# A change to a kernel

A Trainium2 kernel in Tile for eight cores. Each change is traced through the code before it is run; then its result is given, and at the end why.

## The inputs

From the reference program:

~~~python
kernel_name = 'mk_flamingo_gated_d1_seqx_r4_5b9086'
~~~

The reference program's inputs, by name, type and shape, before any split over the cores:

~~~text
x: bfloat16 [4, 512, 256]
ctx_1024: bfloat16 [4, 512, 256]
g_xattn: bfloat16 [1]
g_ffn: bfloat16 [1]
L0_xattn_Wq: bfloat16 [256, 256]
L0_xattn_bq: bfloat16 [256]
L0_xattn_Wk: bfloat16 [256, 256]
L0_xattn_bk: bfloat16 [256]
L0_xattn_Wv: bfloat16 [256, 256]
L0_xattn_bv: bfloat16 [256]
L0_xattn_Wo: bfloat16 [256, 256]
L0_xattn_bo: bfloat16 [256]
L0_ffn_q_node_w: bfloat16 [15, 256]
L0_ffn_q_node_b: bfloat16 [15]
L0_ffn_q_w1: bfloat16 [16, 256, 64]
L0_ffn_q_b1: bfloat16 [16, 64]
L0_ffn_q_w2: bfloat16 [16, 64, 256]
L0_ffn_q_b2: bfloat16 [16, 256]
L0_ffn_k_node_w: bfloat16 [15, 256]
L0_ffn_k_node_b: bfloat16 [15]
L0_ffn_k_w1: bfloat16 [16, 256, 64]
L0_ffn_k_b1: bfloat16 [16, 64]
L0_ffn_k_w2: bfloat16 [16, 64, 256]
L0_ffn_k_b2: bfloat16 [16, 256]
L0_ffn_v_node_w: bfloat16 [15, 256]
L0_ffn_v_node_b: bfloat16 [15]
L0_ffn_v_w1: bfloat16 [16, 256, 64]
L0_ffn_v_b1: bfloat16 [16, 64]
L0_ffn_v_w2: bfloat16 [16, 64, 256]
L0_ffn_v_b2: bfloat16 [16, 256]
~~~

## The kernel

This version passes the check below.

~~~python
from contextlib import ExitStack
import ml_dtypes
import numpy as np
import concourse.bass as bass
from concourse import mybir
from concourse.kernels.custom_comms.operand import DstId, get_peer_info, remote_transfer
from concourse.libnrt import PhysicalAddress, logical_to_physical_core_id
F32 = mybir.dt.float32
F16 = mybir.dt.float16
BF = mybir.dt.bfloat16
ACT = mybir.ActivationFunctionType
ALU = mybir.AluOpType
AX = mybir.AxisListType
BIG = 2.0**100
SHIFT = -16 * float(np.log(2.0))
NODE_POS = {"k": 0, "v": 32, "q": 64}
def input_shard_spec():
    b = ("core_a", "core_b")
    return {"x": (b, None, None), "ctx_1024": (b, None, None)}
def _tree_matrix():
    rows = np.zeros((16, 16), np.float32)
    for leaf in range(16):
        node = leaf + 15
        rights = 0
        while node > 0:
            parent = (node - 1) // 2
            right = node == 2 * parent + 2
            rows[parent, leaf] = 1.0 if right else -1.0
            rights += int(right)
            node = parent
        rows[15, leaf] = -rights
    return rows
def kernel(tc, ins, outs):
    nc = tc.nc
    out = outs[0]
    PE, V, S, G, SP = nc.tensor, nc.vector, nc.scalar, nc.gpsimd, nc.sync
    tree = _tree_matrix()
    bf = ml_dtypes.bfloat16
    def u16(m):
        return np.ascontiguousarray(m).view(np.uint16).reshape(128, -1)
    rm = np.zeros((128, 2), np.float32)
    for h in range(8):
        rm[16 * h : 16 * h + 16, h % 2] = 1.0
    c1 = np.concatenate([u16(np.eye(128).astype(bf)), u16(np.eye(128, dtype=np.float16)), u16(rm)], axis=1)
    c_1 = nc.inline_tensor(c1.view(bf), name="c_1")
    pl = np.zeros((128, 96), np.float16)
    nb = np.zeros((128, 2), bf)
    pm = np.zeros((96, 1024), bf)
    for n in NODE_POS.values():
        pl[n : n + 16, n : n + 16] = tree
        pl[n + 15, n + 16] = 1.0
        nb[n + 15] = 1.0
        pm[n : n + 16] = np.repeat(np.eye(16), 64, axis=1) * -BIG
    future = [np.arange(128)[:, None] > 2 * np.arange(64)[None, :] + p for p in range(2)]
    fm = (np.concatenate(future, axis=1) * -BIG).astype(bf)
    c2 = np.concatenate([u16(fm), u16(pl), u16(nb), u16(np.eye(128, dtype=np.float32))], axis=1)
    c_2 = nc.inline_tensor(c2.view(bf), name="c_2")
    c_pm = nc.inline_tensor(pm, name="c_pm")
    mk = np.zeros((2, 128, 256), np.float32)
    for p in range(2):
        mk[p] = np.where(np.arange(256)[None, :] <= 2 * np.arange(128)[:, None] + p, 0.0, -1e30)
    c_mask = nc.inline_tensor(mk, name="c_mask")
    with (
        tc.sbuf_pool(name="w", bufs=1) as W,
        tc.sbuf_pool(name="wk", bufs=2) as WK,
        tc.psum_pool(name="ps", bufs=3) as PS,
        tc.psum_pool(name="po", bufs=1) as PO,
    ):
        idle = W.tile([128, 512], BF, name="idle")
        warm = W.tile([128, 2], F32, name="warm")
        V.memset(warm[:], 0.0)
        V.memset(idle[:], 0.0)
        obank = PO.tile([128, 512], F32, name="obank")
        o_acc = obank[:, 0:272].rearrange("p (h d) -> p h d", h=16)
        V.memset(obank[:, 272:512], 0.0)
        par = V.snap(V.partition_id() % 2)
        kvpeer = W.tile([128, 2, 2, 256], F16, name="kvpeer")
        every = W.tile([128, 2, 8, 256], BF, name="every")
        def sb(shape, dt, name, src=None):
            t = W.tile(shape, dt, name=name)
            if src is not None:
                SP.dma_start(out=t[:], in_=src)
            return t
        wraw = {}
        def loadw(n, eng=SP):
            wraw[n] = W.tile([128, 2, 256], BF, name=n + "_raw")
            eng.dma_start(out=wraw[n][:], in_=ins["L0_xattn_" + n].rearrange("(t p) d -> p t d", p=128))
        S.activation(warm[:, 0:1], warm[:, 1:2], ACT.Exp)
        x2 = W.tile([128, 2, 512], BF, name="x2")
        S.dma_start(out=x2[:], in_=ins["x"][0].rearrange("(t q two) d -> q t (two d)", t=2, two=2))
        cs1 = sb([128, 260], BF, "cs1", c_1[:, :])
        idbf = cs1[:, 0:128]
        id16 = cs1[:, 128:256].bitcast(F16)
        rowm = cs1[:, 256:260].bitcast(F32)
        loadw("Wk")
        ctx_sb = W.tile([128, 4, 256], BF, name="ctx_sb")
        cv = ins["ctx_1024"][0].rearrange("(t p) d -> p t d", p=128)
        SP.dma_start(out=ctx_sb[:, 0:2], in_=cv[:, 0:2])
        loadw("Wq", S)
        bcb = W.tile([128, 4], BF, name="bcb")
        G.dma_start(out=bcb[:, 0:2], in_=ins["L0_xattn_bq"].rearrange("(t p) -> p t", p=128))
        G.dma_start(out=bcb[:, 2:4], in_=ins["L0_xattn_bk"].rearrange("(t p) -> p t", p=128))
        cs2 = sb([128, 482], BF, "cs2", c_2[:, :])
        pleaf = cs2[0:96, 128:224].bitcast(F16)
        nbc = cs2[0:96, 224:225]
        id32 = cs2[:, 226:482].bitcast(F32)
        loadw("Wv")
        SP.dma_start(out=ctx_sb[:, 2:4], in_=cv[:, 2:4])
        x_sb = W.tile([128, 2, 256], BF, name="x_sb")
        future = W.tile([128, 64], BF, name="future")
        nw_raw = W.tile([96, 256], BF, name="nw_raw")
        V.memset(nw_raw[:], 0.0)
        b2_s = W.tile([96, 3, 256], BF, name="b2_s")
        V.memset(b2_s[:], 0.0)
        V.memset(every[:, 0], 0.0)
        V.memset(every[:, 1, 0:4], 0.0)
        for r in range(4, 8, 2):
            S.copy(every[:, 1, r : r + 2], idle.rearrange("p (r d) -> p r d", r=2))
        w1, w2, w1raw = {}, {}, {}
        def load1(n):
            w1raw[n] = sb([128, 16, 128], BF, "w1r" + n, ins[f"L0_ffn_{n}_w1"].rearrange("l (p e) h -> p l (e h)", e=2))
            w1[n] = W.tile([128, 2, 16, 64], BF, name="w1" + n)
        def load2(n):
            w2[n] = sb([128, 8, 256], BF, "w2" + n, ins[f"L0_ffn_{n}_w2"].rearrange("(m l) h o -> (l h) m o", l=2))
        def loadb(i, n):
            o = NODE_POS[n]
            SP.dma_start(out=pm_s[o + 16 : o + 17, :], in_=ins[f"L0_ffn_{n}_b1"].rearrange("l h -> (l h)").unsqueeze(0))
            SP.dma_start(out=b2_s[o : o + 16, i, :], in_=ins[f"L0_ffn_{n}_b2"][:, :])
        pm_s = sb([96, 1024], BF, "pm_s", c_pm[:, :])
        bvb = sb([128, 256], BF, "bvb", ins["L0_xattn_bv"][:].unsqueeze(0).to_broadcast([128, 256]))
        gg = W.tile([128, 2], BF, name="gg")
        SP.dma_start(out=gg[:, 0:1], in_=ins["g_xattn"][:].unsqueeze(0).to_broadcast([128, 1]))
        loadw("Wo")
        bob = sb([128, 256], BF, "bob", ins["L0_xattn_bo"][:].unsqueeze(0).to_broadcast([128, 256]))
        load1("k")
        for n, o in NODE_POS.items():
            SP.dma_start(out=nw_raw[o : o + 15, :], in_=ins[f"L0_ffn_{n}_node_w"][:, :])
        for i, n in enumerate(NODE_POS):
            loadb(i, n)
        load2("k")
        for n, o in NODE_POS.items():
            SP.dma_start(out=nbc[o : o + 15, :], in_=ins[f"L0_ffn_{n}_node_b"][:].unsqueeze(1))
        load1("v")
        load2("v")
        load1("q")
        load2("q")
        SP.dma_start(out=gg[:, 1:2], in_=ins["g_ffn"][:].unsqueeze(0).to_broadcast([128, 1]))
        phalf = W.tile([128, 1], F32, name="phalf")
        G.memset(phalf[:], -0.5)
        shift = W.tile([128, 1], F32, name="shift")
        G.memset(shift[:], SHIFT)
        PT = [W.tile([128, 2 * t + 2, 16, 128], BF, name=f"PT{t}") for t in range(2)]
        for t in range(2):
            G.memset(PT[t][:, 2 * t + 1, :, 0:64], 0.0)
        V16 = W.tile([128, 4, 16, 17], F16, name="V16")
        nsel = W.tile([96, 2, 3, 128], F16, name="nsel")
        def ps(dt=F32, n=512):
            return PS.tile([128, n], dt, tag="m", name="m")
        def fill(n, w=128):
            for _ in range(n):
                PE.matmul(obank[:, 272 : 272 + w], lhsT=idle[:, 0:128], rhs=idle[:, 0:w], start=False, stop=True, skip_group_check=True)
        wT = {}
        def transw(n, copy):
            p = ps(BF, 1024)
            for dc in range(2):
                for oc in range(2):
                    PE.transpose(p[:, dc * 256 + oc * 128 : dc * 256 + (oc + 1) * 128], wraw[n][:, oc, dc * 128 : (dc + 1) * 128], idbf[:])
            wT[n] = W.tile([128, 2, 256], BF, name=n + "_T")
            copy(wT[n][:], p[:, 0:512].rearrange("p (a b) -> p a b", a=2))
        def layernorm(src, dst, t):
            st = WK.tile([128, 6], F32, name="st")
            ag = WK.tile([128, 2], F32, name="ag")
            rs = WK.tile([128, 1], F32, name="rs")
            V.bn_stats(st[:], src[:, t, :])
            V.bn_aggr(ag[:], st[:])
            V.tensor_scalar(rs[:], ag[:, 1:2], 1e-5, None, op0=ALU.add)
            G.tensor_tensor(rs[:], rs[:], phalf[:], op=ALU.pow)
            return lambda: V.tensor_scalar(dst[:, t, :], src[:, t, :], ag[:, 0:1], rs[:, 0:1], op0=ALU.subtract, op1=ALU.mult)
        xn = W.tile([128, 2, 256], F16, name="xn")
        xst = W.tile([128, 2, 6], F32, name="xst")
        xag = W.tile([128, 2, 2], F32, name="xag")
        xrs = W.tile([128, 2], F32, name="xrs")
        bcol = W.tile([128, 4], F32, name="bcol")
        bqm = W.tile([128, 2, 2], F32, name="bqm")
        xnT = W.tile([128, 2, 256], F16, name="xnT")
        Q32 = W.tile([128, 2, 2, 256], F16, name="Q32")
        ctxT = W.tile([128, 2, 512], BF, name="ctxT")
        KT = W.tile([128, 2, 512], F16, name="KT")
        tg = W.tile([128, 2], F32, name="tg")
        xb = W.tile([128, 2, 256], F32, name="xb")
        tgbo = W.tile([128, 256], F32, name="tgbo")
        nbn = W.tile([96, 1], F32, name="nbn")
        def arrange(n, half):
            ls = slice(8 * half, 8 * half + 8)
            G.tensor_copy(w1[n][:, :, ls], w1raw[n][:, ls].rearrange("p l (e h) -> p e l h", e=2))
        def x_stats(t):
            V.bn_stats(xst[:, t], x2[:, t, bass.ds(par * 256, 256)])
            V.bn_aggr(xag[:, t], xst[:, t])
        def x_scale(t):
            V.tensor_scalar(xrs[:, t : t + 1], xag[:, t, 1:2], 1e-5, None, op0=ALU.add)
            G.tensor_tensor(xrs[:, t : t + 1], xrs[:, t : t + 1], phalf[:], op=ALU.pow)
        def x_norm(t):
            x_stats(t)
            x_scale(t)
        def x_apply(t):
            xt = x2[:, t, bass.ds(par * 256, 256)]
            V.tensor_scalar(xn[:, t, :], xt, xag[:, t, 0:1], xrs[:, t : t + 1], op0=ALU.subtract, op1=ALU.mult)
        def ctx_transpose(half):
            hs = slice(half * 256, half * 256 + 256)
            p = ps(BF, 1024)
            for dc in range(2):
                for t in range(2):
                    PE.transpose(p[:, dc * 256 + t * 128 : dc * 256 + (t + 1) * 128], ctx_sb[:, 2 * half + t, dc * 128 : (dc + 1) * 128], idbf[:])
            V.tensor_copy(ctxT[:, :, hs], p[:, 0:512].rearrange("p (a b) -> p a b", a=2))
        def keys(half, gs, on_act=False):
            hs = slice(half * 256, half * 256 + 256)
            for g in gs:
                p = ps()
                for dc in range(2):
                    PE.matmul(p[:, 0:256], lhsT=wT["Wk"][:, dc, g * 128 : (g + 1) * 128], rhs=ctxT[:, dc, hs], start=dc == 0, stop=dc == 1)
                if not on_act:
                    V.tensor_scalar(KT[:, g, hs], p[:, 0:256], bcol[:, 2 + g : 3 + g], None, op0=ALU.add)
                else:
                    S.activation(KT[:, g, hs], p[:, 0:256], ACT.Identity, bias=bcol[:, 2 + g : 3 + g])
        def qtrans(t):
            ts = slice(t * 128, (t + 1) * 128)
            p = ps(F16, 1024)
            for dc in range(2):
                PE.transpose(p[:, dc * 128 : (dc + 1) * 128], xn[:, t, dc * 128 : (dc + 1) * 128], id16[:])
            V.tensor_copy(xnT[:, :, ts], p[:, 0:256].rearrange("p (a b) -> p a b", a=2))
        def queries(t, g, on_act=()):
            ts = slice(t * 128, (t + 1) * 128)
            p = ps()
            for dc in range(2):
                PE.matmul(p[:, 0:128], lhsT=wT["Wq"][:, dc, g * 128 : (g + 1) * 128], rhs=xnT[:, dc, ts], start=dc == 0, stop=dc == 1)
            for hh in range(2):
                if hh in on_act:
                    S.activation(Q32[:, g, hh, ts], p[:, 0:128], ACT.Identity, bias=bqm[:, hh, g : g + 1], scale=rowm[:, hh : hh + 1])
                else:
                    V.tensor_scalar(Q32[:, g, hh, ts], p[:, 0:128], bcol[:, g : g + 1], rowm[:, hh : hh + 1], op0=ALU.add, op1=ALU.mult)
        def vals(kbs):
            for kb in kbs:
                p = ps()
                for dc in range(2):
                    PE.matmul(p[:, 0:256], lhsT=ctxT[:, dc, kb * 128 : (kb + 1) * 128], rhs=wT["Wv"][:, dc, :], start=dc == 0, stop=dc == 1)
                V.tensor_tensor(V16[:, kb, :, 0:16], p[:, 0:256].rearrange("p (h d) -> p h d", h=16), bvb[:].rearrange("p (h d) -> p h d", h=16), op=ALU.add)
        idx = {"k": 0, "v": 1, "q": 2}
        O16 = W.tile([128, 2, 256], F16, name="O16")
        x1 = W.tile([128, 2, 256], F32, name="x1")
        z = W.tile([128, 2, 256], F32, name="z")
        zh = W.tile([128, 2, 2, 128], F16, name="zh")
        zl = W.tile([128, 2, 2, 128], F16, name="zl")
        sel = W.tile([96, 2, 128], F16, name="sel")
        nwT = W.tile([128, 2, 96], BF, name="nwT")
        def node_weights():
            p = ps(BF, 1024)
            nwv = nw_raw.rearrange("n (p e) -> n e p", e=2)
            for e in range(2):
                PE.transpose(p[:, e * 96 : (e + 1) * 96], nwv[:, e, :], idbf[0:96, 0:96])
            V.tensor_copy(nwT[:], p[:, 0:192].rearrange("p (a b) -> p a b", a=2))
        def heads(j):
            r, g, hh = j // 4, j // 2 % 2, j % 2
            return 8 * g + 2 * r + hh
        keep = W.tile([128, 64], BF, name="keep")
        def drop_future(a):
            dst = PT[1][:, 3, 8 * a : 8 * a + 8, 64:128]
            V.tensor_tensor(dst, dst, keep[:].unsqueeze(1).to_broadcast([128, 8, 64]), op=ALU.min)
        def score(t, kb, a, ST):
            q0 = 128 * t if kb < 2 * t + 1 else 128 * t + 64
            w = 128 * (t + 1) - q0
            diag = kb >= 2 * t and kb < 3
            s = ST.tile([128, 1024], F32, tag="st", name="st")
            halves = s.rearrange("p (i x) -> p i x", i=2)[:, :, 0 : 4 * w].rearrange("p i (h q) -> p i h q", h=4)
            for i in range(2 if diag else 0):
                PE.matmul(halves[:, i, :, 0:64], lhsT=idbf[:], rhs=future[:].unsqueeze(1).to_broadcast([128, 4, 64]), start=True, stop=False, skip_group_check=True)
            for g in range(2):
                for i in range(2):
                    r = 2 * a + i
                    rs = slice(32 * r, 32 * r + 32)
                    c0 = i * 512 + g * 2 * w
                    PE.matmul(s[:, c0 : c0 + 2 * w], lhsT=KT[rs, g, kb * 128 : (kb + 1) * 128], rhs=Q32[rs, g, :, q0 : q0 + w], start=not diag, stop=True, skip_group_check=diag)
            dst = PT[t][:, kb, 8 * a : 8 * a + 8, 128 - w : 128]
            S.activation(dst.rearrange("p (i h) q -> p i h q", i=2), halves, ACT.Exp, bias=shift[:, 0:1], scale=0.25)
        rcs = W.tile([128, 2, 16], F32, name="rcs")
        def normalize(t, o):
            V.reciprocal(rcs[:, t], o[:, :, 16])
            V.tensor_tensor(O16[:, t, :].rearrange("p (h d) -> p h d", h=16), o[:, :, 0:16], rcs[:, t].unsqueeze(2).to_broadcast([128, 16, 16]), op=ALU.mult)
        flag = W.tile([1, 1], mybir.dt.int32, name="flag")
        def guard():
            ge = WK.tile([128, 32], F32, name="ge")
            rv = rcs.rearrange("p t h -> p (t h)")
            V.tensor_scalar(ge[:], rv, 2.0**-110, None, op0=ALU.is_ge)
            V.scalar_tensor_tensor(ge[:], rv, 2.0**100, ge[:], op0=ALU.is_le, op1=ALU.mult)
            ok = WK.tile([128, 2], F32, name="ok")
            G.memset(ok[:, 1:2], 1.0)
            V.tensor_reduce(ok[:, 0:1], ge[:], axis=AX.X, op=ALU.min)
            yield
            p = ps()
            PE.matmul(p[0:1, 0:1], lhsT=ok[:, 0:1], rhs=ok[:, 1:2], start=True, stop=True)
            V.tensor_copy(flag[:], p[0:1, 0:1])
            yield
        def attend_with_max():
            masks = W.tile([128, 2, 256], F32, name="masks")
            S.dma_start(out=masks[:], in_=c_mask.rearrange("two q k -> q two k"))
            mask = W.tile([128, 256], F32, name="mask")
            V.tensor_copy(mask[:], masks[:, bass.ds(par, 1)].rearrange("q o k -> q (o k)"))
            quad = W.tile([128, 4], F32, name="quad")
            V.memset(quad[:], 0.0)
            for r in range(4):
                V.memset(quad[32 * r : 32 * r + 32, r : r + 1], 1.0)
            with tc.For_i(0, 16) as h:
                g, r, hh = h // 8, h % 8 // 2, h % 2
                qh = WK.tile([128, 256], F16, name="qh")
                qv = Q32.rearrange("p g h q -> p (g h) q")
                V.tensor_copy(qh[:], qv[:, bass.ds(g * 2 + hh, 1)].rearrange("p o q -> p (o q)"))
                m = WK.tile([128, 1], F32, name="mh")
                V.tensor_copy(m[:], quad[:, bass.ds(r, 1)])
                V.tensor_scalar(qh[:], qh[:], m[:, 0:1], None, op0=ALU.mult)
                kh = WK.tile([128, 512], F16, name="kh")
                V.tensor_copy(kh[:], KT[:, bass.ds(g, 1)].rearrange("p o k -> p (o k)"))
                vh = WK.tile([128, 4, 17], F16, name="vh")
                V.tensor_copy(vh[:], V16[:, :, bass.ds(h, 1)].rearrange("p k o d -> p k (o d)"))
                for t in range(2):
                    nk = 256 * (t + 1)
                    p = ps()
                    PE.matmul(p[:, 0:nk], lhsT=qh[:, t * 128 : (t + 1) * 128], rhs=kh[:, 0:nk], start=True, stop=True)
                    s = WK.tile([128, 512], F32, name="s")
                    if t:
                        V.tensor_copy(s[:, 0:256], p[:, 0:256])
                    V.tensor_tensor(s[:, nk - 256 : nk], p[:, nk - 256 : nk], mask[:], op=ALU.add)
                    mx = WK.tile([128, 1], F32, name="mx")
                    V.tensor_reduce(mx[:], s[:, 0:nk], axis=AX.X, op=ALU.max, negate=True)
                    nmx = WK.tile([128, 1], F32, name="nmx")
                    V.tensor_scalar(nmx[:], mx[:], 0.25, None, op0=ALU.mult)
                    P = WK.tile([128, 512], F16, name="P")
                    S.activation(P[:, 0:nk], s[:, 0:nk], ACT.Exp, bias=nmx[:, 0:1], scale=0.25)
                    pt = ps(F16, 1024)
                    for kb in range(nk // 128):
                        PE.transpose(pt[:, kb * 128 : (kb + 1) * 128], P[:, kb * 128 : (kb + 1) * 128], id16[:])
                    Pt = WK.tile([128, 512], F16, name="Pt")
                    S.copy(Pt[:, 0:nk], pt[:, 0:nk])
                    o = o_acc
                    for kb in range(nk // 128):
                        PE.matmul(o[:, 0, :], lhsT=Pt[:, kb * 128 : (kb + 1) * 128], rhs=vh[:, kb, :], start=kb == 0, stop=kb == nk // 128 - 1)
                    rc = WK.tile([128, 1], F32, name="rc")
                    V.reciprocal(rc[:], o[:, 0, 16:17])
                    V.tensor_scalar(O16[:, t, bass.ds(h * 16, 16)], o[:, 0, 0:16], rc[:, 0:1], None, op0=ALU.mult)
        def values(t, order):
            o = o_acc
            for n, kb in enumerate(order):
                for j in range(16):
                    PE.matmul(o[:, heads(j), :], lhsT=PT[t][:, kb, j, :], rhs=V16[:, kb, heads(j), :], start=n == 0 and j == 0, stop=n == len(order) - 1 and j == 15, skip_group_check=True)
                    if j % 8 == 7:
                        yield
            normalize(t, o)
            yield
        def project(t):
            yield 3
            OT = WK.tile([128, 2, 128], F16, name="OT")
            p = ps(F16, 1024)
            for dc in range(2):
                PE.transpose(p[:, dc * 128 : (dc + 1) * 128], O16[:, t, dc * 128 : (dc + 1) * 128], id16[:])
            V.tensor_copy(OT[:], p[:, 0:256].rearrange("p (a b) -> p a b", a=2))
            yield 2
            p = ps()
            for dc in range(2):
                PE.matmul(p[:, 0:256], lhsT=OT[:, dc, :], rhs=wT["Wo"][:, dc, :], start=dc == 0, stop=dc == 1)
            V.scalar_tensor_tensor(x1[:, t, :], p[:, 0:256], tg[:, 0:1], xb[:, t, :], op0=ALU.mult, op1=ALU.add)
            apply = layernorm(x1, z, t)
            yield 9
            apply()
            yield 0
            zv = z[:, t, :].rearrange("n (p e) -> n e p", e=2)
            p = ps()
            for e in range(2):
                PE.transpose(p[:, e * 128 : (e + 1) * 128], zv[:, e, :], id32[:])
            pz = p[:, 0:256].rearrange("p (a b) -> p a b", a=2)
            V.tensor_copy(zh[:, t], pz)
            V.tensor_tensor(zl[:, t], pz, zh[:, t], op=ALU.subtract)
            yield 3
            p = ps()
            for e in range(2):
                PE.matmul(p[0:96, 0:128], lhsT=nwT[:, e, :], rhs=zh[:, t, e, :], start=e == 0, stop=False)
            yield 2
            for e in range(2):
                PE.matmul(p[0:96, 0:128], lhsT=nwT[:, e, :], rhs=zl[:, t, e, :], start=False, stop=e == 1)
            bits = WK.tile([96, 128], F16, name="bits")
            V.tensor_scalar(bits[:], p[0:96, 0:128], nbn[:, 0:1], None, op0=ALU.is_ge)
            yield 2
            p = ps()
            PE.matmul(p[0:96, 0:128], lhsT=pleaf[:], rhs=bits[:], start=True, stop=True)
            for n, o in NODE_POS.items():
                V.tensor_scalar(nsel[o : o + 32, t, idx[n], :], p[o : o + 32, 0:128], 0.0, None, op0=ALU.not_equal)
            V.tensor_scalar(sel[:, t, :], p[0:96, 0:128], 0.0, None, op0=ALU.is_equal)
        KV2 = [W.tile([128, 2, 256], F16, name=f"KV2_{t}") for t in range(2)]
        Q2 = W.tile([128, 2, 2, 128], F16, name="Q2")
        evac = [0]
        done = set()
        def relu(dst, src, on_act=False):
            evac[0] += 1
            if evac[0] % 2 and not on_act:
                V.tensor_scalar(dst, src, 0.0, None, op0=ALU.max)
            else:
                S.activation(dst, src, ACT.Relu)
        hpool = []
        def hidden_mm(n, t, half, mm, p):
            m = 4 * half + mm
            sl = p[:, mm * 128 : (mm + 1) * 128]
            for e in range(2):
                PE.matmul(sl, lhsT=w1[n][:, e, 2 * m : 2 * m + 2, :].rearrange("p l h -> p (l h)"), rhs=zh[:, t, e, :], start=e == 0, stop=False)
            PE.matmul(sl, lhsT=pm_s[:, m * 128 : (m + 1) * 128], rhs=nsel[:, t, idx[n], :], start=False, stop=True)
        held = []
        def hidden(n, t, hT, hold=False):
            for half in range(2):
                p = ps() if (n, t, half) == ("k", 0, 0) else hpool[0].tile([128, 512], F32, tag="h", name="h")
                if hold:
                    held.append(p)
                for mm in range(4):
                    hidden_mm(n, t, half, mm, p)
                    if mm == 3 and not hold:
                        relu(hT[:, 4 * half : 4 * half + 4, :], p.rearrange("p (a b) -> p a b", a=4), t == 0 and n != "q")
                    yield
            if hold:
                for half in range(2):
                    relu(hT[:, 4 * half : 4 * half + 4, :], held[half].rearrange("p (a b) -> p a b", a=4), True)
            done.add(("h", n, t))
        def leaves(n, t, hT):
            i = idx[n]
            p = ps()
            if n == "v":
                for m in range(8):
                    PE.matmul(p[:, 0:256], lhsT=hT[:, m, :], rhs=w2[n][:, m, :], start=m == 0, stop=False)
                    if m % 2:
                        yield
                PE.matmul(p[:, 0:256], lhsT=sel[:, t, :], rhs=b2_s[:, i, :], start=False, stop=True)
                V.tensor_copy(KV2[t][:, 1, :], p[:, 0:256])
            else:
                for oc in range(2):
                    sl = p[:, oc * 128 : (oc + 1) * 128]
                    for m in range(8):
                        PE.matmul(sl, lhsT=w2[n][:, m, oc * 128 : (oc + 1) * 128], rhs=hT[:, m, :], start=m == 0, stop=False)
                        if m % 4 == 3:
                            yield
                    PE.matmul(sl, lhsT=b2_s[:, i, oc * 128 : (oc + 1) * 128], rhs=sel[:, t, :], start=False, stop=True)
                if n == "k":
                    V.tensor_copy(KV2[t][:, 0, :], p[:, 0:256])
                else:
                    V.tensor_copy(Q2[:, t], p[:, 0:256].rearrange("p (a b) -> p a b", a=2))
            done.add((n, t))
        def hidden_again(n, t, hT):
            with tc.For_i(0, 8) as m:
                wc = WK.tile([128, 2, 128], BF, name="wc")
                V.tensor_copy(wc[:], w1[n][:, :, bass.ds(2 * m, 2), :].rearrange("p e l h -> p e (l h)"))
                pc = WK.tile([96, 128], BF, name="pc")
                V.tensor_copy(pc[:], pm_s[:, bass.ds(m * 128, 128)])
                p = ps()
                for e in range(2):
                    PE.matmul(p[:, 0:128], lhsT=wc[:, e, :], rhs=zh[:, t, e, :], start=e == 0, stop=False)
                PE.matmul(p[:, 0:128], lhsT=pc[:], rhs=nsel[:, t, idx[n], :], start=False, stop=True)
                V.tensor_scalar(hT[:, bass.ds(m, 1), :].rearrange("p o q -> p (o q)"), p[:, 0:128], 0.0, None, op0=ALU.max)
        def held_again():
            with tc.For_i(0, 4) as mm:
                for half in range(2):
                    m = 4 * half + mm
                    wc = WK.tile([128, 2, 128], BF, name="wc")
                    V.tensor_copy(wc[:], w1["q"][:, :, bass.ds(2 * m, 2), :].rearrange("p e l h -> p e (l h)"))
                    pc = WK.tile([96, 128], BF, name="pc")
                    V.tensor_copy(pc[:], pm_s[:, bass.ds(m * 128, 128)])
                    p = ps()
                    for e in range(2):
                        PE.matmul(p[:, 0:128], lhsT=wc[:, e, :], rhs=zh[:, 0, e, :], start=e == 0, stop=False)
                    PE.matmul(p[:, 0:128], lhsT=pc[:], rhs=nsel[:, 0, idx["q"], :], start=False, stop=True)
                    V.tensor_copy(held[half][:, bass.ds(mm * 128, 128)], p[:, 0:128])
        def key_leaves_again(hT):
            acc = W.tile([128, 256], F32, name="acc")
            p = ps()
            for oc in range(2):
                PE.matmul(p[:, oc * 128 : (oc + 1) * 128], lhsT=b2_s[:, 0, oc * 128 : (oc + 1) * 128], rhs=sel[:, 0, :], start=True, stop=True)
            V.tensor_copy(acc[:], p[:, 0:256])
            with tc.For_i(0, 8) as m:
                wc = WK.tile([128, 256], BF, name="wc2")
                V.tensor_copy(wc[:], w2["k"][:, bass.ds(m, 1), :].rearrange("p o c -> p (o c)"))
                hc = WK.tile([128, 128], F16, name="hc")
                V.tensor_copy(hc[:], hT[:, bass.ds(m, 1), :].rearrange("p o q -> p (o q)"))
                p = ps()
                for oc in range(2):
                    PE.matmul(p[:, oc * 128 : (oc + 1) * 128], lhsT=wc[:, oc * 128 : (oc + 1) * 128], rhs=hc[:], start=True, stop=True)
                V.tensor_tensor(acc[:], acc[:], p[:, 0:256], op=ALU.add)
            V.tensor_copy(KV2[0][:, 0, :], acc[:])
        pend = [None]
        def second():
            if pend[0] is not None and next(pend[0], "end") == "end":
                pend[0] = None
        def pipeline(work, flush=True, early=False):
            for n, t, hT in work:
                hold = (n, t) == ("q", 0)
                g = hidden(n, t, hT, hold)
                for c in range(8):
                    next(g)
                    if c == 7 and not hold:
                        next(g, None)
                    yield
                    for _ in range(0 if hold else 2 if c >= 4 else 5 if early and c == 3 else 0):
                        if pend[0] is not None:
                            second()
                            yield
                if hold:
                    next(g, None)
                while pend[0] is not None:
                    second()
                    yield
                pend[0] = leaves(n, t, hT)
            while flush and pend[0] is not None:
                second()
                yield
        def new_hT():
            return WK.tile([128, 8, 128], F16, name="hT", bufs=6)
        def merge(main, side):
            for n in side:
                for _ in range(n):
                    next(main, None)
            for _ in main:
                pass
        fin = W.tile([128, 2, 256], BF, name="fin")
        hctx = ExitStack()
        with ExitStack() as comm:
            def engines(arm, rank, to):
                a, b = (PhysicalAddress.from_phys(logical_to_physical_core_id(arm.logical - arm.logical % 8 + r, arm.node_id_4, trn_type="TRN2")) for r in (rank, to))
                return get_peer_info(a, b).peer_dma_mask
            def send(to, sem, src, dst_of, own=None):
                for arm in tc.SwitchCoreId([mybir.EngineType.Pool], n=128):
                    rank = arm.logical % 8
                    base = arm.logical - rank
                    peer = PhysicalAddress.from_phys(logical_to_physical_core_id(base + to(rank), arm.node_id_4, trn_type="TRN2"))
                    info = get_peer_info(arm.pa, peer)
                    dst = dst_of(rank)
                    part = src
                    if own and rank == 0:
                        part, dst = src[:, 0:own], dst[:, 0:own]
                    cc.remote_dma_fused(
                        [remote_transfer(dst_ids=[DstId(rid=peer.rid, pnc=peer.pnc)], dma_engine_mask=info.peer_dma_mask, remote_sem=cc.sems[sem(rank)].sem, src=part, dst=dst)]
                    )
            with tc.manual_schedule(engines={mybir.EngineType.PE, mybir.EngineType.Activation, mybir.EngineType.DVE, mybir.EngineType.Pool}):
                PE.addr_align(256, offset=190, max_nops=0)
                fill(15, 240)
                transw("Wk", S.copy)
                x_norm(0)
                transw("Wq", S.copy)
                V.tensor_copy(bcol[:], bcb[:])
                for c in range(2):
                    V.tensor_scalar(bqm[:, c], bcol[:, 0:2], rowm[:, c : c + 1], None, op0=ALU.mult)
                V.bn_stats(xst[:, 1], x2[:, 1, bass.ds(par * 256, 256)])
                x_apply(0)
                V.bn_aggr(xag[:, 1], xst[:, 1])
                x_scale(1)
                G.memset(V16[:, :, :, 16:17], 1.0)
                G.memset(nsel[:], 0.0)
                ctx_transpose(0)
                qtrans(0)
                V.tensor_copy(future[:], cs2[:, bass.ds(par * 64, 64)])
                keys(0, (0,), True)
                queries(0, 0)
                queries(0, 1, (0, 1))
                keys(0, (1,))
                transw("Wv", V.tensor_copy)
                x_apply(1)
                with tc.psum_pool(name="st", bufs=2) as ST:
                    v0, v1 = values(0, [0, 1]), values(1, [0, 1, 2, 3])
                    pj = project(0)
                    def go(g, n=1):
                        for _ in range(n):
                            next(g, None)
                    score(0, 0, 0, ST)
                    score(0, 0, 1, ST)
                    qtrans(1)
                    transw("Wo", V.tensor_copy)
                    queries(1, 0)
                    queries(1, 1)
                    score(0, 1, 0, ST)
                    vals((0,))
                    V.tensor_copy(x_sb[:], x2[:, :, bass.ds(par * 256, 256)])
                    vals((1,))
                    score(0, 1, 1, ST)
                    S.activation(tg[:, 0:1], gg[:, 0:1], ACT.Tanh)
                    G.tensor_scalar(tgbo[:], bob[:], tg[:, 0:1], None, op0=ALU.mult)
                    G.tensor_tensor(xb[:, 0, :], tgbo[:], x_sb[:, 0, :], op=ALU.add)
                    G.tensor_scalar(nbn[:], nbc, -1.0, None, op0=ALU.mult)
                    arrange("k", 0)
                    score(1, 0, 0, ST)
                    ctx_transpose(1)
                    V.tensor_scalar(keep[:], future[:], 0.0, 3e38, op0=ALU.is_equal, op1=ALU.mult)
                    go(v0, 2)
                    fill(2)
                    go(v0, 3)
                    keys(1, (0,), True)
                    score(1, 0, 1, ST)
                    node_weights()
                    go(pj, 2)
                    score(1, 1, 0, ST)
                    go(pj)
                    keys(1, (1,), True)
                    fill(4)
                    arrange("k", 1)
                    G.tensor_tensor(xb[:, 1, :], tgbo[:], x_sb[:, 1, :], op=ALU.add)
                    score(1, 1, 1, ST)
                    vals((2,))
                    score(1, 2, 0, ST)
                    go(v1, 2)
                    go(pj)
                    vals((3,))
                    cc = comm.enter_context(tc.collective(replica_groups=[list(range(8))], shared_outs=[kvpeer[:], every[:]], sems=9))
                    for n in ("v", "q"):
                        arrange(n, 0)
                        arrange(n, 1)
                    go(pj)
                    score(1, 2, 1, ST)
                    go(pj)
                    go(v1, 2)
                    go(pj)
                    score(1, 3, 0, ST)
                    go(pj)
                    score(1, 3, 1, ST)
                    drop_future(0)
                    drop_future(1)
                H = hctx.enter_context(tc.psum_pool(name="h", bufs=3))
                X = hctx.enter_context(tc.psum_pool(name="x", bufs=1))
                hpool.append(H)
                p1, gd = project(1), guard()
                def before():
                    yield 4
                    go(v1, 2)
                    yield 3
                    go(v1, 3)
                    go(p1)
                    yield 5
                    go(p1)
                    next(gd)
                    yield 2
                    go(p1)
                    yield 2
                    next(gd)
                    yield 5
                    go(p1)
                    S.activation(tg[:, 1:2], gg[:, 1:2], ACT.Tanh)
                    yield 4
                    go(p1)
                    yield 4
                hk, hv = new_hT(), new_hT()
                main = pipeline([("k", 0, hk), ("v", 0, hv), ("q", 0, new_hT())], flush=False)
                for n in before():
                    for _ in range(n):
                        next(main)
            safe = nc.values_load(flag[0:1, 0:1], min_val=0, max_val=128)
            with tc.If(safe < 128):
                attend_with_max()
                for t in range(2):
                    again = project(t)
                    for _ in range(9 if t == 0 else 5):
                        next(again, None)
                hidden_again("k", 0, hk)
                key_leaves_again(hk)
                hidden_again("v", 0, hv)
                held_again()
            with tc.manual_schedule(engines={mybir.EngineType.PE, mybir.EngineType.Activation, mybir.EngineType.DVE, mybir.EngineType.Pool}):
                go(p1, 2)
                next(main)
                next(main)
                go(p1)
                for _ in main:
                    pass
                for _ in pipeline([("k", 1, new_hT()), ("q", 1, new_hT())], flush=False):
                    pass
            parts = [(0, KV2[0][:], kvpeer[:, 0]), (1, KV2[1][:, 0], kvpeer[:, 1, 0]), (2, KV2[1][:, 1], kvpeer[:, 1, 1])]
            def exchange(some):
                for i, src, dst in some:
                    send(lambda r: r ^ 1, lambda r: i, src, lambda r: dst)
                for i, src, dst in some:
                    cc.wait_inc(cc.sems[i], 16, acquire=[dst])
            exchange(parts[0:2])
            kv = [KV2[0][:], kvpeer[:, 0], KV2[1][:], kvpeer[:, 1]]
            def softmax2(t):
                p = X.tile([128, 512], F32, tag="x", name="x")
                for j in range(4):
                    for oc in range(2):
                        PE.matmul(p[:, j * 128 : (j + 1) * 128], lhsT=Q2[:, t, oc, :], rhs=kv[j][:, 0, oc * 128 : (oc + 1) * 128], start=oc == 0, stop=oc == 1)
                mx = WK.tile([128, 1], F32, name="mx2")
                V.tensor_reduce(mx[:], p[:], axis=AX.X, op=ALU.max, negate=True)
                nmx = WK.tile([128, 1], F32, name="nmx2")
                V.tensor_scalar(nmx[:], mx[:], 0.0625, None, op0=ALU.mult)
                P2 = WK.tile([128, 512], F16, name="P2")
                den = WK.tile([128, 1], F32, name="den2")
                S.activation(P2[:], p[:], ACT.Exp, bias=nmx[:, 0:1], scale=0.0625, accum_out=den[:, 0:1])
                yield
                pt = ps(F16, 1024)
                for j in range(4):
                    PE.transpose(pt[:, j * 128 : (j + 1) * 128], P2[:, j * 128 : (j + 1) * 128], id16[:])
                PT2 = WK.tile([128, 512], F16, name="PT2")
                V.tensor_copy(PT2[:], pt[:, 0:512])
                rs = WK.tile([128, 1], F32, name="rs2")
                V.reciprocal(rs[:], den[:])
                rt = WK.tile([128, 1], F32, name="rt2")
                V.tensor_tensor(rt[:], rs[:], tg[:, 1:2], op=ALU.mult)
                yield
                po = ps() if t else X.tile([128, 512], F32, tag="x", name="x")
                for j in range(4):
                    PE.matmul(po[:, 0:256], lhsT=PT2[:, j * 128 : (j + 1) * 128], rhs=kv[j][:, 1, :], start=j == 0, stop=j == 3)
                    if j == 2:
                        yield
                V.scalar_tensor_tensor(fin[:, t, :], po[:, 0:256], rt[:, 0:1], x1[:, t, :], op0=ALU.mult, op1=ALU.add)
                yield
            s0, s1 = softmax2(0), softmax2(1)
            with tc.manual_schedule(engines={mybir.EngineType.PE, mybir.EngineType.Activation, mybir.EngineType.DVE}):
                rest = pipeline([("v", 1, new_hT())], early=True)
                for _ in range(4):
                    next(rest)
                next(s0)
                while ("h", "v", 1) not in done:
                    next(rest)
                next(s1)
                for _ in rest:
                    pass
                next(s0)
                next(s1)
                next(s0)
                next(s1)
            exchange(parts[2:3])
            with tc.manual_schedule(engines={mybir.EngineType.PE, mybir.EngineType.DVE}):
                next(s0)
                next(s1)
            hctx.close()
            groups = [(0, 2, 4, 6), (1, 5), (3, 7)]
            slots = [slice(2, 8, 2), slice(1, 8, 4), slice(3, 8, 4)]
            group_of = {r: i for i, ranks in enumerate(groups) for r in ranks}
            for t in range(2):
                send(lambda r: 0, lambda r: 3 + 3 * t + group_of[r], fin[:, t, :], lambda r: every[:, t, r, :], own=2)
            for t in range(2):
                for i, ranks in enumerate(groups):
                    for arm in tc.SwitchCoreId([mybir.EngineType.Pool], n=128):
                        if arm.logical % 8 == 0:
                            cc.wait_inc(cc.sems[3 + 3 * t + i], sum(engines(arm, r, 0).bit_count() for r in ranks), acquire=[every[:, t, slots[i]]])
            ov = out.rearrange("b (t q two) d -> t q b two d", t=2, two=2)
            for arm in tc.SwitchCoreId([mybir.EngineType.SP], n=128):
                if arm.logical % 8 == 0:
                    for t in range(2):
                        SP.dma_start(out=ov[t][:, 0, 0], in_=fin[:, t, :])
                    for t in range(2):
                        for dst, i in ((ov[t][:, 1:4, 0], 0), (ov[t][:, 0:4:2, 1], 1), (ov[t][:, 1:4:2, 1], 2)):
                            SP.dma_start(out=dst, in_=every[:, t, slots[i]])
~~~

## The check

Each version is built for the chip and then run in the instruction-level simulator with its race detector on. The run must end, and the outputs must be finite and agree with the reference within bounds. A version can fail by a data race, a semaphore race, a deadlock, NaN or inf, wrong values, a read of memory that it has not written, or a refusal by the build. The simulator fills memory that was never written with NaN and refuses most reads of bytes that still belong to an earlier tile. Tile gives a tile its slot at its first write; tiles of one tag take their slots in the order in which the code first writes them, while other ready work may be reordered; a deadlock over slots is found when the kernel is built.

## Change 1, to the kernel above

~~~diff
--- before.py
+++ after.py
@@ -631,15 +631,14 @@
                     go(v1, 2)
                     yield 3
                     go(v1, 3)
+                    next(gd)
                     go(p1)
                     yield 5
                     go(p1)
-                    next(gd)
                     yield 2
                     go(p1)
-                    yield 2
                     next(gd)
-                    yield 5
+                    yield 6
                     go(p1)
                     S.activation(tg[:, 1:2], gg[:, 1:2], ACT.Tanh)
                     yield 4
~~~

### Trace

1. The diff touches only `before()`, which interleaves `main`, `v1`, `p1` and `gd`.
 - First `next(gd)` moves up, ahead of the first `go(p1)`. It touches `rcs`, `ge`, `ok`, on DVE and Pool.
 - Second `next(gd)` now directly follows the third `go(p1)`. It touches one `ps()` tile of tag "m" (three slots) and `flag`.
 - `yield 2` goes and `yield 5` becomes `yield 6`. The total drops from 4+3+5+2+2+5+4+4 = 29 to 4+3+5+2+6+4+4 = 28 calls of `next(main)` before the `tc.If`.

2. Does the earlier guard read `rcs[:, 1]` before it is written? `normalize(1, o)` runs on the ninth resumption of `v1`: eight yields come from four blocks times two. The resumptions are 2 and 2 in the score block, then `go(v1, 2)` and `go(v1, 3)`, which makes 9. `V.reciprocal(rcs[:, t], ...)` is thus traced before `next(gd)`. Row 0 was written when `v0` got its five resumptions. The DVE dependency needs a wait, which Tile emits for the read after write. `ok[:, 1:2]` is set by `G.memset` before the PE matmul, also a tracked dependency.

3. Main's steps by number. Steps 1 to 8 are `hidden` k. Steps 9 to 12 are v chunks 0 to 3. Step 13 is v chunk 4, 14 and 15 are k leaves, 16 is v chunk 5, 17 and 18 are leaves, 19 is v chunk 6, 20 is the fifth `second()` (the bias matmul and the `KV2[0]` copy), and 21 is v chunk 7. Steps 22 to 29 are the eight held q chunks.

4. Can the guard's moved `ps()` tile jam the three slots? The second `gd` now comes at step 14, formerly 16. The leaves-k tile is first written at step 14 and lives to step 20. `p1`'s third resumption then takes a tile, read by `V.scalar_tensor_tensor(x1...)`; the guard takes the third and `V.tensor_copy(flag[:], ...)` reads it at once. The next "m" tile is for the fifth `go(p1)`, now at step 24. If it takes the leaves-k slot, its release was traced at step 20. No engine queue holds a waiter ahead of its releaser. The guard matmul's bank is separate from the open leaves-k group, so its `start=True` clears no bits of that group.

5. `layernorm` and `apply()`: the fourth `go(p1)` still follows the third, now at step 20 where it was 21. `apply` needs the Pool `pow`, traced at the third resumption, and nothing on Pool waits for a later DVE instruction. The five `p1` resumptions before the If are unchanged, so `zh[:, 1]` and `zl[:, 1]` exist and the later `go(p1, 2)` begins with the node matmuls, as before.

6. Does the lost step matter? With 28 steps, chunk 8 of q (half 1, mm 3, columns 384:512) is not issued before the If. `held_again` needs `held[0]` and `held[1]`. `held.append(p)` runs at the start of each half, at steps 22 and 26, so both entries exist. Both tiles have also been written and have slots: halves use H in order k1, v0, v1, q0, q1, and the last two reuse slots whose relus were traced at steps 8 and 16.

7. Branch not taken: the first `next(main)` after the If issues step 29, with `start=e == 0` on columns 384:512. It clears the bank's written-bits, but the three earlier groups there are complete, and clearing leaves data alone. The next call runs the two relus over both held tiles and starts leaves v. The relus therefore follow the last matmul, and no unwritten column is read.

8. Branch taken: `V.tensor_copy(held[half][:, bass.ds(mm * 128, 128)], ...)` fills 384:512, then step 29 overwrites it. Does it use repaired inputs? It reads `zh[:, 0]` and `nsel[:, 0]`, which `project(0)` with nine resumptions has rewritten inside the If. The value is the same one. DVE write then PE write on one tile is ordered by Tile.

9. After the If, the two `next(main)` calls cover steps 29 and 30 instead of 30 and 31, then `go(p1)` writes `nsel[:, 1]` and `sel[:, 1]`. Leaves v's tile still precedes `p1`'s tile in the order of first writes. `for _ in main` finishes leaves v, and the following pipeline for t=1 comes after `p1` ends. The leaves-v read of `sel[:, 0]` is unaffected. Two "m" tiles are live there, within three slots.

10. `flag` is written at step 14, still before `nc.values_load`. The branch test sees the same value.

11. The riskiest new access is q's last matmul group landing after the conditional. It is closed by the relus over `held` running in `next(g, None)`, which follows all eight chunks, and by `held.append(p)` running before the branch. The moved guard read is closed by the ninth `v1` resumption. No fault remains; the forecast is a pass.

Verdict before the run: it passes the check (chance of passing: 93 in 100).

### Result

The version passed the check.

## Why change 1 passed

A near version read memory that it had not written, or went out of bounds:

~~~text
concourse.bass_interp.WorkerFailure: Worker process crashed during simulation: 1 (exit code 1), 2 (exit code 1), 3 (exit code 1), 4 (exit code 1), 5 (exit code 1), 6 (exit code 1), 7 (exit code 1), 8 (exit code 1)
Worker 1 raised RuntimeError: Attempt to read data for sbuf tensor sel_212 (id: 61) accessed memory that's uninitialized
(The other workers' errors are in this exception's `raised`, and on stderr.)
~~~

From that version to this one:

~~~diff
--- before.py
+++ after.py
@@ -634,9 +634,10 @@
                     next(gd)
                     go(p1)
-                    yield 3
-                    next(gd)
+                    yield 5
+                    go(p1)
                     yield 2
                     go(p1)
-                    yield 9
+                    next(gd)
+                    yield 6
                     go(p1)
                     S.activation(tg[:, 1:2], gg[:, 1:2], ACT.Tanh)
~~~

The easiest thing to break was the number of `go(p1)` calls. `project(1)` has seven yields, so its last statements, the writes of `nsel[...]` and `sel[:, t, :]` for t = 1, run on the eighth resumption. This version keeps five `go(p1)` in `before()`; `go(p1, 2)` and `go(p1)` after the `If` make eight. The fifth also writes `zh[:, 1]`, which the five resumptions of the rescue branch for t = 1 match.

The near version has four `go(p1)` in `before()`: its `yield 3` and `next(gd)` stand where this version has `yield 5` and `go(p1)`. Four and three make seven, so `p1` halts before the statements of the eighth. `nsel` was zeroed by `G.memset(nsel[:], 0.0)`, but nothing else writes `sel[:, 1, :]`. The message names `sel_212` as uninitialized; the reader is likely a bias matmul of `leaves("k", 1, ...)`. The rule is the simulator's refusal of unwritten bytes, and the count comes from the code.

The other moves are harmless: the first `next(gd)` follows `normalize(1, o)`, and 28 main steps instead of 29 merely put the last held matmul group after the `If`, before its relus.

On a chip. No chip run of this version is shown, and a pass in the simulator leaves that open.

The trace in hindsight. The forecast was right. Step 5 decided it, with "The five `p1` resumptions before the If are unchanged", and step 9 carried that count to `sel[:, 1]`; the near version's message confirms that one resumption fewer leaves it unwritten. Step 11 nevertheless named the held chunk as the riskiest access rather than this count.

Step 6 is false in "relus were traced at steps 8 and 16". The second slot belongs to the first half of v, whose relu comes with mm = 3, at step 12; 16 is v chunk 5. The conclusion stands, as step 12 also precedes step 26. The pass settles the doubts over slots, since a deadlock over slots is found when the kernel is built, and the doubt over the chunk after the branch for the path that the simulator took; the other side of the `If` was not shown by any run.

To carry over. When calls that resume a generator are moved or merged among interleaved streams, count the resumptions of each generator over all its call sites, and check that the one holding its last writes is reached before their first reader.
